# A change to a kernel

A Trainium2 kernel in Tile for eight cores. Each change is traced through the code before it is run; then its result is given, and at the end why.

## The inputs

From the reference program:

~~~python
kernel_name = 'mk_macaron_d2_jaxref_r8_ed6a13'
~~~

The reference program's inputs, by name, type and shape, before any split over the cores:

~~~text
L0_attn_x: bfloat16 [4, 256, 256]
L0_attn_Wq: bfloat16 [2048, 256]
L0_attn_Wk: bfloat16 [512, 256]
L0_attn_Wv: bfloat16 [512, 256]
L0_attn_Wo: bfloat16 [256, 2048]
L0_ffn_w_gate_up: bfloat16 [2048, 256]
L0_ffn_w_down: bfloat16 [256, 1024]
L1_attn_W_qkv: bfloat16 [768, 256]
L1_attn_W_o: bfloat16 [256, 256]
L1_ffn_gate_w: bfloat16 [8, 256]
L1_ffn_w_gate: bfloat16 [8, 256, 176]
L1_ffn_w_up: bfloat16 [8, 256, 176]
L1_ffn_w_down: bfloat16 [8, 176, 256]
L1_ffn_sw_gate: bfloat16 [256, 704]
L1_ffn_sw_up: bfloat16 [256, 704]
L1_ffn_sw_down: bfloat16 [704, 256]
L1_ffn_shared_gate_w: bfloat16 [256, 1]
~~~

## The kernel

This version passes the check below.

~~~python
import numpy as np
import ml_dtypes
from concourse import bass, mybir
from concourse.libnrt import PhysicalAddress
from concourse.replica_groups import get_dma_mask_from_physical, logical_to_physical_core_id
F32 = mybir.dt.float32
BF = mybir.dt.bfloat16
FH = mybir.dt.float16
FR = mybir.dt.float32r
ALU = mybir.AluOpType
ACT = mybir.ActivationFunctionType
AX = mybir.AxisListType
NEG = -1.0e30
TOK = ("core_a", "core_b")
def input_shard_spec():
    return {
        "L0_attn_x": (TOK, "hbm", None),
        "L0_ffn_w_down": (None, "hbm"),
        "L0_attn_Wq": ("hbm", None),
        "L0_attn_Wk": ("hbm", None),
        "L0_attn_Wv": ("hbm", None),
        "L0_attn_Wo": (None, "hbm"),
        "L1_attn_W_o": (None, "hbm"),
    }
def _tables():
    inv0 = 1.0 / 10000.0 ** (np.arange(0, 128, 2, dtype=np.float32) / 128)
    inv1 = 1.0 / 10000.0 ** (np.arange(0, 16, 2, dtype=np.float32) / 16)
    ident = np.eye(128, dtype=np.float32)
    perm0 = np.zeros((128, 128), np.float32)
    for m in range(128):
        if m < 64:
            perm0[m + 64, m] = -1.0
        else:
            perm0[m - 64, m] = 1.0
    perm1 = np.zeros((128, 128), np.float32)
    for m in range(128):
        if m % 2 == 0:
            perm1[m + 1, m] = -1.0
        else:
            perm1[m - 1, m] = 1.0
    rowm = np.zeros((128, 8), np.float32)
    for p in range(128):
        rowm[p, p // 16] = 1.0
    i = np.arange(128)[:, None]
    j = np.arange(128)[None, :]
    tri = np.where(j <= i, 0.0, NEG).astype(np.float32)
    zero = np.zeros((128, 128), np.float32)
    halves = []
    tabs = []
    for half in range(2):
        pos = np.arange(128, dtype=np.float32) + 128 * half
        f0 = np.repeat(inv0, 2)[:, None] * pos[None, :]
        f1 = np.tile(np.repeat(inv1, 2), 8)[:, None] * pos[None, :]
        m0 = tri if half == 0 else zero
        m1 = np.full((128, 128), NEG, np.float32) if half == 0 else zero
        halves.append(np.concatenate(
            [m0, tri, m1], axis=1))
        sp0 = np.roll(np.sin(f0), 64, axis=0)
        tabs.append(np.concatenate([np.cos(f0), sp0, np.cos(f1), np.sin(f1)], axis=1))
    masks = np.concatenate(halves).astype(ml_dtypes.bfloat16)
    tabs = np.concatenate(tabs).astype(np.float32)
    stat = np.concatenate([ident, perm1], axis=1).astype(np.float16)
    statf = np.concatenate([ident, perm0, np.ones((128, 128), np.float32)], axis=1).astype(np.float32)
    return masks, tabs, stat, statf, rowm, ident.astype(ml_dtypes.bfloat16)
def _peer(arm, r):
    lg = arm.logical - arm.logical % 8 + r
    ph = logical_to_physical_core_id(lg, 0, trn_type="TRN2")
    return PhysicalAddress.from_phys(ph), get_dma_mask_from_physical(arm.pa.phys, ph)
def kernel(tc, ins, outs):
    nc = tc.nc
    out = outs[0]
    POOL = mybir.EngineType.Pool
    mask_np, tab_np, stat_np, statf_np, rowm_np, identb_np = _tables()
    identb_d = nc.inline_tensor(identb_np, name="identb_tab")
    mask_d = nc.inline_tensor(mask_np, name="mask_tab")
    tab_d = nc.inline_tensor(tab_np, name="rope_tab")
    statf_d = nc.inline_tensor(statf_np, name="statf_tab")
    stat_d = nc.inline_tensor(stat_np, name="stat_tab")
    rowm_d = nc.inline_tensor(rowm_np, name="rowm_tab")
    with (
        tc.manual_schedule(engines={POOL, mybir.EngineType.SP}),
        tc.tile_pool(name="const", bufs=1) as cp,
        tc.tile_pool(name="wts", bufs=1) as wp,
        tc.tile_pool(name="work", bufs=2) as sp,
        tc.tile_pool(name="small", bufs=4) as mp,
        tc.tile_pool(name="ps", bufs=1, space=bass.MemoryType.PSUM) as pp,
    ):
        def psA(name="A"):
            return pp.tile([128, 512], F32, name=name, tag="A", bufs=3)
        def psB(name="B", dt=F32):
            return pp.tile([128, 512 if dt == F32 else 1024], dt, name=name, tag="B", bufs=3)
        def psC(name="C"):
            return pp.tile([128, 512], F32, name=name, tag="C", bufs=1)
        stat = cp.tile([128, 256], FH, name="stat")
        statf = cp.tile([128, 384], F32, name="statf")
        permr = cp.tile([128, 256], FR, name="permr")
        identb = cp.tile([128, 128], BF, name="identb")
        xin = cp.tile([128, 256], BF, name="xin")
        masks = cp.tile([128, 3 * 128], BF, name="masks")
        tabs = cp.tile([128, 4 * 128], F32, name="tabs")
        rowm = cp.tile([128, 8], F32, name="rowm")
        nGU = wp.tile([128, 8, 256], BF, name="nGU")
        nD = wp.tile([128, 2, 512], BF, name="nD")
        nQ = wp.tile([128, 8, 256], BF, name="nQ")
        nK = wp.tile([128, 2, 256], BF, name="nK")
        nV = wp.tile([128, 2, 256], BF, name="nV")
        nO = wp.tile([128, 2, 1024], BF, name="nO")
        nQKV1 = wp.tile([128, 3, 256], BF, name="nQKV1")
        nO1 = wp.tile([128, 2, 128], BF, name="nO1")
        nGW = wp.tile([8, 256], BF, name="nGW")
        ha = nc.scalar.partition_id() % 2
        nc.sync.dma_start(out=identb[:], in_=identb_d[:, :])
        nc.sync.dma_start(out=xin[:], in_=ins["L0_attn_x"][0])
        gu = ins["L0_ffn_w_gate_up"]
        half = nc.sync.partition_id() % 2
        nc.scalar.dma_start(out=nGU[:, 0:4], in_=gu[bass.ds(ha * 512, 512), :].rearrange("(b p) h -> p b h", p=128))
        nc.sync.dma_start(out=nGU[:, 4:8],
                          in_=gu[bass.ds(half * 512 + 1024, 512), :].rearrange("(b p) h -> p b h", p=128))
        nc.sync.dma_start(out=stat[:], in_=stat_d[:, :])
        nc.sync.dma_start(out=nD[:], in_=ins["L0_ffn_w_down"].rearrange("(b p) i -> p b i", p=128))
        nc.sync.dma_start(out=nK[:], in_=ins["L0_attn_Wk"].rearrange("(b p) h -> p b h", p=128))
        nc.sync.dma_start(out=nV[:], in_=ins["L0_attn_Wv"].rearrange("(b p) h -> p b h", p=128))
        nc.sync.dma_start(out=nQ[:], in_=ins["L0_attn_Wq"].rearrange("(b p) h -> p b h", p=128))
        def touch(dst, src):
            nc.vector.tensor_copy(dst, src)
        def load2():
            nc.sync.dma_start(out=statf[:], in_=statf_d[:, :])
            nc.sync.dma_start(out=tabs[:], in_=tab_d[bass.ds(half * 128, 128), :])
            nc.sync.dma_start(out=masks[:], in_=mask_d[bass.ds(half * 128, 128), :])
        def load2b():
            nc.sync.dma_start(out=nO[:], in_=ins["L0_attn_Wo"].rearrange("(b p) i -> p b i", p=128))
            for i in range(3):
                nc.sync.dma_start(out=nQKV1[:, i, :], in_=ins["L1_attn_W_qkv"][bass.ds(half * 128 + i * 256, 128), :])
            nc.sync.dma_start(out=nO1[:], in_=ins["L1_attn_W_o"].rearrange("(b p) h -> p b h", p=128))
            nc.sync.dma_start(out=nGW[:], in_=ins["L1_ffn_gate_w"][:, :])
            nc.sync.dma_start(out=rowm[:], in_=rowm_d[:, :])
            for k in range(2):
                nc.sync.dma_start(out=sgw[:, k, :], in_=ins["L1_ffn_shared_gate_w"][k * 128:(k + 1) * 128, :])
        wG = wp.tile([128, 2, 2112], BF, name="wG")
        wU = wp.tile([128, 2, 2112], BF, name="wU")
        wD = wp.tile([128, 17, 256], BF, name="wD")
        wR = wp.tile([128, 2, 9], BF, name="wR")
        sgw = wp.tile([128, 2, 1], BF, name="sgw")
        def load3(t, rn, sn):
            for k in range(2):
                nc.sync.dma_start(
                    out=t[:, k, 0:1408].rearrange("p (e i) -> p e i", e=8),
                    in_=ins[rn][:, k * 128:(k + 1) * 128, :].rearrange("e p i -> p e i"))
                nc.sync.dma_start(out=t[:, k, 1408:2112], in_=ins[sn][k * 128:(k + 1) * 128, :])
        def load4():
            nc.sync.dma_start(out=wD[:, 0:11, :],
                              in_=ins["L1_ffn_w_down"].rearrange("e i h -> (e i) h").rearrange("(c p) h -> p c h", p=128))
            sd = ins["L1_ffn_sw_down"]
            nc.sync.dma_start(out=wD[:, 11:16, :], in_=sd[0:640, :].rearrange("(c p) h -> p c h", p=128))
            nc.sync.dma_start(out=wD[0:64, 16, :], in_=sd[640:704, :])
        ident = stat[:, 0:128]
        rot0 = (permr[:, 0:128], permr[:, 128:256])
        rot1 = (ident, stat[:, 128:256])
        identf = statf[:, 0:128]
        ones = statf[:, 256:384]
        tab0 = tabs[:, 0:256].rearrange("p (a t) -> p a t", a=2)
        tab1 = tabs[:, 256:512].rearrange("p (a t) -> p a t", a=2)
        mask0 = masks[:, 0:128]
        mask1 = masks[:, 128:384]
        epsm = cp.tile([128, 1], F32, name="epsm")
        nc.gpsimd.memset(epsm[:], -0.5)
        m1 = wp.tile([128, 3072], BF, name="m1")
        m2 = wp.tile([128, 3072], BF, name="m2")
        m3 = wp.tile([128, 3072], BF, name="m3")
        o1 = wp.tile([128, 3072], BF, name="o1")
        o2 = wp.tile([128, 3072], BF, name="o2")
        o3 = wp.tile([128, 3072], BF, name="o3")
        W1, W2, W3 = (m1, o1), (m2, o2), (m3, o3)
        k0o = wp.tile([128, 512], FR, name="k0o")
        v0o = wp.tile([128, 512], FH, name="v0o")
        kv1 = wp.tile([128, 528], FH, name="kv1")
        kv1o = wp.tile([128, 528], FH, name="kv1o")
        fin = wp.tile([128, 8, 256], BF, name="fin")
        nc.gpsimd.memset(kv1[:], 1.0)
        copy_flip = [0]
        def evac(dst, src, eng=None):
            if eng is None:
                copy_flip[0] ^= 1
                eng = copy_flip[0]
            if eng:
                nc.vector.tensor_copy(dst, src)
            else:
                nc.scalar.copy(dst, src)
        def transpose_into(dst, blocks, eng=None):
            ps = psB("tps", BF)
            for i, b in enumerate(blocks):
                nc.tensor.transpose(ps[:, i * 128:(i + 1) * 128], b, identb[:])
            evac(dst, ps[:, 0:len(blocks) * 128], eng)
        warm_ps = pp.tile([128, 512], F32, name="warm", tag="W", bufs=1)
        zeros = cp.tile([128, 240], BF, name="zeros")
        nc.vector.memset(zeros[:], 0.0)
        nc.vector.memset(fin[:], 0.0)
        for i in range(22):
            nc.tensor.matmul(warm_ps[:, 0:240], lhsT=zeros[:, 0:128], rhs=zeros[:], start=(i == 0), stop=True,
                             skip_group_check=True)
        def warm(src, n):
            for i in range(n):
                nc.tensor.matmul(warm_ps[:, 0:240], lhsT=ident, rhs=src[:, 0:240], start=False, stop=True, skip_group_check=True)
        def preload(fn, after):
            t = mp.tile([128, 1], F32, name="pre")
            nc.scalar.activation(t[:], after, fn)
        with tc.collective(
            replica_groups=[list(range(8))],
            shared_outs=[o1[:], o2[:], o3[:], k0o[:], v0o[:], kv1o[:], fin[:]],
            sems=8,
        ) as cc:
            def to_partner(mine, other, sem):
                for arm in tc.SwitchCoreId([POOL], n=128):
                    me = arm.logical % 8
                    pa, mk = _peer(arm, me ^ 1)
                    cc.remote_dma(other, mine, remote_sem=sem, pid=pa.pnc, routing_id=pa.rid, dma_engine_mask=mk)
                cc.wait_inc(sem, 16, acquire=[other])
            def prep1():
                for hk in range(2):
                    transpose_into(m1[:, hk * 1024:(hk + 1) * 1024],
                                   [nGU[:, b, hk * 128:(hk + 1) * 128] for b in range(8)])
                to_partner(m1[:, 0:2048], o1[:, 0:2048], cc.sems[0])
                transpose_into(m1[:, 2048:3072],
                               [nD[:, b, ic * 128:(ic + 1) * 128] for ic in range(4) for b in range(2)])
                to_partner(m1[:, 2048:3072], o1[:, 2048:3072], cc.sems[7])
                touch(statf[:, 0:1], m1[:, 3071:3072])
                load2()
            def prep2():
                for hk in range(2):
                    transpose_into(m2[:, hk * 1024:(hk + 1) * 1024],
                                   [nQ[:, b, hk * 128:(hk + 1) * 128] for b in range(8)])
                transpose_into(m2[:, 2048:3072],
                               [t[:, b, hk * 128:(hk + 1) * 128] for t in (nK, nV) for hk in range(2) for b in range(2)])
                to_partner(m2[:], o2[:], cc.sems[1])
                touch(nO[:, 0, 0:1], m2[:, 3071:3072])
                load2b()
            def prep3():
                for q in range(2):
                    transpose_into(m3[:, q * 1024:(q + 1) * 1024],
                                   [nO[:, b, hd * 128:(hd + 1) * 128] for hd in range(4 * q, 4 * q + 4) for b in range(2)], 0)
                transpose_into(m3[:, 2048:3072],
                               [nQKV1[:, b, hk * 128:(hk + 1) * 128] for hk in range(2) for b in range(3)]
                               + [nO1[:, b, :] for b in range(2)], 0)
                to_partner(m3[:], o3[:], cc.sems[2])
                touch(wU[:, 0, 0:1], m3[:, 3071:3072])
                load3(wU, "L1_ffn_w_up", "L1_ffn_sw_up")
                load4()
                ps = psB("gwps", BF)
                for k in range(2):
                    nc.tensor.transpose(ps[:, k * 8:(k + 1) * 8], nGW[:, k * 128:(k + 1) * 128], identb[0:8, 0:8])
                for k in range(2):
                    nc.scalar.copy(wR[:, k, 0:8], ps[:, k * 8:(k + 1) * 8])
                    nc.scalar.copy(wR[:, k, 8:9], sgw[:, k, :])
            def stats0(x):
                st = mp.tile([128, 6], F32, name="st")
                mv = mp.tile([128, 2], F32, name="mv")
                nc.vector.bn_stats(st[:], x)
                nc.vector.bn_aggr(mv[:], st[:])
                nm = mp.tile([128, 1], F32, name="nmean")
                nc.vector.tensor_scalar(nm[:], mv[:, 0:1], -1.0, None, ALU.mult)
                ve = mp.tile([128, 1], F32, name="ve")
                nc.gpsimd.tensor_scalar(ve[:], mv[:, 1:2], 1e-5, None, ALU.add)
                r = mp.tile([128, 1], F32, name="r")
                nc.gpsimd.tensor_tensor(r[:], ve[:], epsm[:], ALU.pow)
                return nm, r
            def stats(x, s):
                nm = mp.tile([128, 1], F32, name="nmean")
                nc.vector.tensor_scalar(nm[:], s[:], -1.0 / 256, None, ALU.mult)
                sq = sp.tile([128, 256], F32, name="sq")
                ss = mp.tile([128, 1], F32, name="ss2")
                nc.scalar.activation(sq[:], x, ACT.Square, bias=nm[:], accum_out=ss[:])
                ve = mp.tile([128, 1], F32, name="ve")
                nc.gpsimd.tensor_scalar(ve[:], ss[:], 1.0 / 256, 1e-5, ALU.mult, ALU.add)
                r = mp.tile([128, 1], F32, name="r")
                nc.gpsimd.tensor_tensor(r[:], ve[:], epsm[:], ALU.pow)
                return nm, r
            def residual(ps, c, x):
                xn = sp.tile([128, 256], F32, name="xres", bufs=3)
                s = mp.tile([128, 1], F32, name="xsum")
                nc.vector.scalar_tensor_tensor(xn[:], ps, c, x, ALU.mult, ALU.add, accum_out=s[:])
                return xn, s
            def transposed(xb, lo=None):
                ps = psB("xps", FH)
                srcs = [xb] if lo is None else [xb, lo]
                for i, t in enumerate(srcs):
                    for k in range(2):
                        nc.tensor.transpose(ps[:, (2 * i + k) * 128:(2 * i + k + 1) * 128],
                                            t[:, k * 128:(k + 1) * 128], ident)
                n = 2 * len(srcs)
                xT = sp.tile([128, n, 128], FH, name="xT%d" % n)
                nc.vector.tensor_copy(xT[:].rearrange("p k t -> p (k t)"), ps[:, 0:n * 128])
                return xT
            def centred(x, nm, split=False):
                xb = sp.tile([128, 256], FH, name="xb")
                nc.vector.tensor_scalar(xb[:], x, nm[:], None, ALU.add)
                if not split:
                    return xb, None
                xl = sp.tile([128, 256], FH, name="xl")
                nc.vector.scalar_tensor_tensor(xl[:], x, nm[:], xb[:], ALU.add, ALU.subtract)
                return xb, xl
            def ffn_head(x, nm, r, eye=None):
                xb, _ = centred(x, nm)
                D = sp.tile([128, 128], FH, name="Dx")
                nc.vector.tensor_scalar(D[:], ident if eye is None else eye, r[:], None, ALU.mult)
                px = psB("xps")
                for k in range(2):
                    nc.tensor.matmul(px[:, k * 128:(k + 1) * 128], lhsT=xb[:, k * 128:(k + 1) * 128], rhs=D[:],
                                     start=True, stop=True)
                xT = sp.tile([128, 2, 128], FH, name="xTf")
                nc.vector.tensor_copy(xT[:].rearrange("p k t -> p (k t)"), px[:, 0:256])
                return xT
            def ffn(x, xT, exp_next, mid=None):
                ps_o = psC("ffo")
                hT = sp.tile([128, 8, 128], FH, name="hT")
                for q in range(2):
                    if q == 1 and mid is not None:
                        mid()
                    w = W1[q]
                    ps = [psA("ffg"), psB("ffu")]
                    for u in range(2):
                        for c in range(4):
                            for k in range(2):
                                o = k * 1024 + u * 512 + c * 128
                                nc.tensor.matmul(ps[u][:, c * 128:(c + 1) * 128], lhsT=w[:, o:o + 128],
                                                 rhs=xT[:, k, :], start=(k == 0), stop=(k == 1))
                    sg = sp.tile([128, 512], FH, name="sg")
                    nc.scalar.activation(sg[:], ps[0][:], ACT.Silu)
                    nc.vector.tensor_tensor(hT[:, 4 * q:4 * q + 4, :].rearrange("p c t -> p (c t)"),
                                            ps[1][:], sg[:], ALU.mult)
                if exp_next:
                    preload(ACT.Exp, sg[:, 0:1])
                for ic in range(8):
                    nc.tensor.matmul(ps_o[:, 0:256], lhsT=hT[:, ic, :],
                                     rhs=W1[ic // 4][:, 2048 + (ic % 4) * 256:2048 + (ic % 4 + 1) * 256],
                                     start=(ic == 0), stop=(ic == 7))
                warm(hT[:, 6:8, :].rearrange("p c t -> p (c t)"), 12)
                return residual(ps_o[:, 0:256], 0.5, x)
            def rope_tables(r, tab):
                D = sp.tile([128, 128], F32, name="Dr")
                nc.vector.tensor_scalar(D[:], identf, r[:], None, ALU.mult)
                ps = psB("rb")
                nc.tensor.matmul(ps[:, 0:128], lhsT=ones, rhs=D[:], start=True, stop=True)
                cs = sp.tile([128, 2, 128], F32, name="cs")
                nc.vector.tensor_tensor(cs[:], tab, ps[:, 0:128].unsqueeze(1).to_broadcast([128, 2, 128]), ALU.mult)
                return cs
            def rope(dst, ps, cs, rot, scale, n, dt):
                t = sp.tile([128, 2, n, 128], dt, name="rt%d" % n)
                p3 = ps.rearrange("p (n t) -> p n t", n=n)
                for a in range(2):
                    nc.vector.tensor_tensor(t[:, a], p3, cs[:, a, :].unsqueeze(1).to_broadcast([128, n, 128]), ALU.mult)
                pr = ps
                for a in range(2):
                    nc.tensor.matmul(pr[:, 0:n * 128], lhsT=rot[a], rhs=t[:, a].rearrange("p n t -> p (n t)"),
                                     start=(a == 0), stop=(a == 1))
                nc.scalar.activation(dst, pr[:, 0:n * 128], ACT.Copy, scale=scale)
            def attn0(x, nm, r):
                nc.scalar.copy(permr[:], statf[:, 0:256])
                xT = transposed(*centred(x, nm, True))
                cs = rope_tables(r, tab0)
                kT = sp.tile([128, 512], FR, name="k0", bufs=1)
                vv = sp.tile([128, 512], FH, name="v0", bufs=1)
                ps = psA("k0")
                for g in range(4):
                    for k in range(4):
                        o = 2048 + (k % 2) * 256 + (g % 2) * 128
                        nc.tensor.matmul(ps[:, g * 128:(g + 1) * 128], lhsT=W2[g // 2][:, o:o + 128], rhs=xT[:, k, :],
                                         start=(k == 0), stop=(k == 3))
                rope(kT[:], ps[:], cs, rot0, 1.0, 4, FR)
                to_partner(kT[:], k0o[:], cc.sems[3])
                ps = psA("v0")
                for s in range(2):
                    for k in range(2):
                        o = 2560 + k * 256
                        nc.tensor.matmul(ps[:, s * 256:(s + 1) * 256], lhsT=xT[:, k, :],
                                         rhs=W2[s][:, o:o + 256], start=(k == 0), stop=(k == 1))
                nc.scalar.activation(vv[:], ps[:], ACT.Copy, scale=r[:])
                to_partner(vv[:], v0o[:], cc.sems[6])
                touch(wG[:, 0, 0:2], vv[:, 0:2])
                touch(wG[:, 0, 0:2], kT[:, 0:2])
                load3(wG, "L1_ffn_w_gate", "L1_ffn_sw_gate")
                qT = [sp.tile([128, 4, 128], FR, name="qT%d" % i, bufs=1) for i in range(4)]
                def project(c4):
                    pq = psA("q0")
                    for c in range(4):
                        h = 4 * c4 + c
                        for k in range(4):
                            o = (k % 2) * 1024 + (h % 8) * 128
                            nc.tensor.matmul(pq[:, c * 128:(c + 1) * 128], lhsT=W2[h // 8][:, o:o + 128],
                                             rhs=xT[:, k, :], start=(k == 0), stop=(k == 3))
                    rope(qT[c4][:].rearrange("p c t -> p (c t)"), pq[:], cs, rot0, float(128 ** -0.5), 4, FR)
                ps_o = psC("ao")
                Ss = {}
                def products(u):
                    g = u // 2
                    go = (g + 2) % 4
                    S = Ss[u] = psA("S")
                    for hh in range(2):
                        h = 2 * u + hh
                        q = qT[h // 4][:, h % 4, :]
                        o = hh * 256
                        nc.tensor.matmul(S[:, o:o + 128], lhsT=q, rhs=kT[:, g * 128:(g + 1) * 128],
                                         start=True, stop=True)
                        nc.tensor.matmul(S[:, o + 128:o + 256], lhsT=q, rhs=k0o[:, go * 128:(go + 1) * 128],
                                         start=True, stop=False)
                        nc.tensor.matmul(S[:, o + 128:o + 256], lhsT=ident, rhs=mask0, start=False, stop=True)
                def softmax(u):
                    S = Ss[u]
                    mx = mp.tile([128, 2], F32, name="mx")
                    ss = mp.tile([128, 2], F32, name="ss")
                    P = sp.tile([128, 2, 256], FH, name="P0", bufs=4)
                    s3 = S[:].rearrange("p (h k) -> p h k", h=2)
                    nc.vector.tensor_reduce(mx[:], s3, AX.X, ALU.max, negate=True)
                    for hh in range(2):
                        nc.scalar.activation(P[:, hh, :], s3[:, hh, :], ACT.Exp, bias=mx[:, hh:hh + 1],
                                             accum_out=ss[:, hh:hh + 1])
                    return P, ss
                def scores(u):
                    products(u)
                    return softmax(u)
                st = {}
                def diag(u):
                    rs = mp.tile([128, 2], F32, name="rs")
                    nc.vector.reciprocal(rs[:], ex[u][1][:])
                    Dh = st["D", u] = sp.tile([128, 2, 128], FH, name="Dh", bufs=3)
                    for hh in range(2):
                        nc.vector.tensor_scalar(Dh[:, hh, :], ident, rs[:, hh:hh + 1], None, ALU.mult)
                def flip(u):
                    pt = st["pt", u] = psB("pt")
                    for kb in range(2):
                        for hh in range(2):
                            nc.tensor.matmul(pt[:, kb * 256 + hh * 128:kb * 256 + (hh + 1) * 128],
                                             lhsT=ex[u][0][:, hh, kb * 128:(kb + 1) * 128], rhs=st["D", u][:, hh, :],
                                             start=True, stop=True)
                def flipped(u, split=False):
                    PT = st["PT", u] = sp.tile([128, 512], FH, name="PT0", bufs=3)
                    pt = st["pt", u]
                    if split:
                        nc.scalar.copy(PT[:, 0:256], pt[:, 0:256])
                        nc.vector.tensor_copy(PT[:, 256:512], pt[:, 256:512])
                    else:
                        nc.scalar.copy(PT[:], pt[:])
                def mix(u):
                    g = u // 2
                    go = (g + 2) % 4
                    ot, PT = st["pt", u], st["PT", u]
                    nc.tensor.matmul(ot[:, 0:256], lhsT=vv[:, g * 128:(g + 1) * 128], rhs=PT[:, 0:256],
                                     start=True, stop=False)
                    nc.tensor.matmul(ot[:, 0:256], lhsT=v0o[:, go * 128:(go + 1) * 128], rhs=PT[:, 256:512],
                                     start=False, stop=True)
                def mixed(u, split=False):
                    aT = st["aT", u] = sp.tile([128, 2, 128], FH, name="aT", bufs=3)
                    ot = st["pt", u]
                    if split:
                        nc.vector.tensor_copy(aT[:, 0, :], ot[:, 0:128])
                        nc.scalar.copy(aT[:, 1, :], ot[:, 128:256])
                    else:
                        nc.vector.tensor_copy(aT[:].rearrange("p c t -> p (c t)"), ot[:, 0:256])
                def project_out(u):
                    for hh in range(2):
                        h = 2 * u + hh
                        nc.tensor.matmul(ps_o[:, 0:256], lhsT=st["aT", u][:, hh, :],
                                         rhs=W3[h // 8][:, (h % 8) * 256:(h % 8 + 1) * 256],
                                         start=(h == 0), stop=(h == 15))
                ex = {}
                project(0)
                project(1)
                ex[0] = scores(0)
                project(2)
                prep3()
                ex[1] = scores(1)
                project(3)
                with tc.manual_schedule(engines={mybir.EngineType.PE, mybir.EngineType.DVE,
                                                 mybir.EngineType.Activation}):
                    diag(0)
                    flip(0)
                    products(2)
                    flipped(0)
                    for t in range(2, 8):
                        if t > 2:
                            project_out(t - 3)
                        if t < 7:
                            products(t + 1)
                        ex[t] = softmax(t)
                        diag(t - 1)
                        mix(t - 2)
                        mixed(t - 2)
                        flip(t - 1)
                        flipped(t - 1)
                    project_out(5)
                    warm(ex[6][0][:, 0, :], 5)
                    diag(7)
                    mix(6)
                    flip(7)
                    mixed(6)
                    warm(ex[7][0][:, 0, :], 3)
                    flipped(7, True)
                    project_out(6)
                    mix(7)
                    mixed(7, True)
                    warm(st["aT", 6][:].rearrange("p c t -> p (c t)"), 4)
                    project_out(7)
                    preload(ACT.Silu, st["aT", 7][:, 1, 0:1])
                    warm(st["PT", 7][:, 256:512], 18)
                    res = residual(ps_o[:, 0:256], 1.0, x)
                return res
            def attn1(x, nm, r):
                xT = transposed(centred(x, nm)[0])
                cs = rope_tables(r, tab1)
                kT, v1 = kv1[:, 0:256], kv1[:, 256:528].rearrange("p (h d) -> p h d", d=17)
                def proj(b):
                    ps = psA("qk1")
                    for c in range(2):
                        for k in range(2):
                            o = 2048 + k * 384 + b * 128
                            nc.tensor.matmul(ps[:, c * 128:(c + 1) * 128], lhsT=W3[c][:, o:o + 128], rhs=xT[:, k, :],
                                             start=(k == 0), stop=(k == 1))
                    return ps
                ps = proj(1)
                rope(kT, ps[:, 0:256], cs, rot1, 1.0, 2, FH)
                ps = psA("v1")
                for c in range(2):
                    for k in range(2):
                        o = 2048 + k * 384 + 256
                        nc.tensor.matmul(ps[:, c * 128:(c + 1) * 128], lhsT=xT[:, k, :], rhs=W3[c][:, o:o + 128],
                                         start=(k == 0), stop=(k == 1))
                nc.scalar.activation(v1[:, :, 0:16], ps[:, 0:256].rearrange("p (h d) -> p h d", d=16), ACT.Copy, scale=r[:])
                to_partner(kv1[:], kv1o[:], cc.sems[4])
                ps = proj(0)
                warm(xT[:].rearrange("p k t -> p (k t)"), 10)
                qT = sp.tile([128, 256], FH, name="q1T", bufs=1)
                rope(qT[:], ps[:, 0:256], cs, rot1, 0.25, 2, FH)
                qm = sp.tile([128, 8, 256], FH, name="qm", bufs=1)
                py = psC("y1")
                p17 = py[:, 0:272].rearrange("p (h d) -> p h d", d=17)
                def scores(u):
                    S = psA("S")
                    s3 = S[:].rearrange("p (h k) -> p h k", h=2)
                    if u < 4:
                        for j in (2 * u, 2 * u + 1):
                            nc.vector.tensor_scalar(qm[:, j, :], qT[:], rowm[:, j:j + 1], None, ALU.mult)
                    for hh in range(2):
                        h = 2 * u + hh
                        c, j = h // 8, h % 8
                        o = hh * 256
                        for t, off, cc_ in ((kv1, 0, c), (kv1o, 128, 1 - c)):
                            nc.tensor.matmul(S[:, o + off:o + off + 128], lhsT=qm[:, j, c * 128:(c + 1) * 128],
                                             rhs=t[:, cc_ * 128:(cc_ + 1) * 128], start=True, stop=False)
                            nc.tensor.matmul(S[:, o + off:o + off + 128], lhsT=ident,
                                             rhs=mask1[:, off:off + 128], start=False, stop=True)
                    mx = mp.tile([128, 2], F32, name="mx")
                    P = sp.tile([128, 2, 256], FH, name="P1", bufs=4)
                    nc.vector.tensor_reduce(mx[:], s3, AX.X, ALU.max, negate=True)
                    for hh in range(2):
                        nc.scalar.activation(P[:, hh, :], s3[:, hh, :], ACT.Exp, bias=mx[:, hh:hh + 1])
                    return P
                def values(u, P):
                    pt = psB("pt", FH)
                    for hh in range(2):
                        for kb in range(2):
                            i = hh * 2 + kb
                            nc.tensor.transpose(pt[:, i * 128:(i + 1) * 128], P[:, hh, kb * 128:(kb + 1) * 128], ident)
                    PT = sp.tile([128, 4, 128], FH, name="PT1", bufs=3)
                    evac(PT[:].rearrange("p c t -> p (c t)"), pt[:, 0:512], u % 2 or u > 5)
                    for hh in range(2):
                        h = 2 * u + hh
                        for kb, t, ho in ((0, kv1, h), (1, kv1o, (h + 8) % 16)):
                            nc.tensor.matmul(py[:, h * 17:(h + 1) * 17], lhsT=PT[:, hh * 2 + kb, :],
                                             rhs=t[:, 256 + ho * 17:256 + (ho + 1) * 17], start=(kb == 0), stop=(kb == 1))
                    return PT
                ex = {}
                for u in range(10):
                    if u < 8:
                        P = ex[u] = scores(u)
                    if u > 1:
                        PT = values(u - 2, ex[u - 2])
                preload(ACT.Silu, P[:, 1, 0:1])
                rsa = sp.tile([128, 16], F32, name="rsa", bufs=1)
                nc.vector.reciprocal(rsa[:], p17[:, :, 16])
                yb = sp.tile([128, 256], FH, name="yb")
                nc.vector.tensor_tensor(yb[:].rearrange("p (h d) -> p h d", h=16), p17[:, :, 0:16],
                                        rsa[:].unsqueeze(2).to_broadcast([128, 16, 16]), ALU.mult)
                ps_o = psC("a1o")
                warm(PT[:, 2:4, :].rearrange("p c t -> p (c t)"), 12)
                yT = transposed(yb)
                for k in range(2):
                    nc.tensor.matmul(ps_o[:, 0:256], lhsT=yT[:, k, :], rhs=W3[k][:, 2816:3072],
                                     start=(k == 0), stop=(k == 1))
                warm(yT[:].rearrange("p c t -> p (c t)"), 12)
                return residual(ps_o[:, 0:256], 1.0, x)
            def moe(x, nm, r, last):
                xT = transposed(*centred(x, nm, True))
                pr = psB("rt")
                for k in range(4):
                    nc.tensor.matmul(pr[:, 0:9], lhsT=xT[:, k, :], rhs=wR[:, k % 2, :], start=(k == 0), stop=(k == 3))
                L = mp.tile([128, 9], F32, name="L")
                nc.vector.tensor_scalar(L[:], pr[:, 0:9], r[:], None, ALU.mult)
                m8 = mp.tile([128, 8], F32, name="m8")
                nc.vector.max(m8[:], L[:, 0:8])
                nb = mp.tile([128, 1], F32, name="nb")
                nc.vector.tensor_scalar(nb[:], m8[:, 0:1], m8[:, 1:2], -0.5, ALU.add, ALU.mult)
                th = mp.tile([128, 9], F32, name="th")
                nc.scalar.activation(th[:, 0:8], L[:, 0:8], ACT.Tanh, bias=nb[:])
                nc.scalar.activation(th[:, 8:9], L[:, 8:9], ACT.Tanh, scale=0.5)
                sh = mp.tile([128, 1], F32, name="sh")
                nc.vector.tensor_scalar(sh[:], th[:, 8:9], 1.0, 0.25, ALU.add, ALU.mult)
                qr = mp.tile([128, 1], F32, name="qr")
                nc.vector.tensor_scalar(qr[:], r[:], 0.25, None, ALU.mult)
                cw = mp.tile([128, 8], F32, name="cw")
                nc.vector.tensor_scalar(cw[:], th[:, 0:8], 1.0, qr[:], ALU.add, ALU.mult)
                nc.vector.scalar_tensor_tensor(cw[:], L[:, 0:8], m8[:, 1:2], cw[:], ALU.is_ge, ALU.mult)
                h = sp.tile([128, 2112], FH, name="hmoe", bufs=1)
                hT = sp.tile([128, 17, 128], FH, name="hmT", bufs=1)
                ps_o = psC("mo")
                done = []
                def down(n0, n1):
                    n = n1 - n0
                    ps = psB("hT", FH)
                    full = 0
                    for i in range(n):
                        c = n0 + i
                        w = 64 if c == 16 else 128
                        nc.tensor.transpose(ps[0:w, i * 128:(i + 1) * 128], h[:, c * 128:c * 128 + w], ident)
                        full += w == 128
                    if full:
                        evac(hT[:, n0:n0 + full, :].rearrange("p c t -> p (c t)"), ps[:, 0:full * 128])
                    if full < n:
                        evac(hT[0:64, 16, :], ps[0:64, full * 128:(full + 1) * 128])
                    for i in range(n):
                        c = n0 + i
                        w = 64 if c == 16 else 128
                        done.append(c)
                        nc.tensor.matmul(ps_o[:, 0:256], lhsT=hT[0:w, c, :], rhs=wD[0:w, c, :],
                                         start=(len(done) == 1), stop=(len(done) == 17))
                for j in (4, 5, 0, 1, 2, 3):
                    pg, pu = psA("mg"), psB("mu")
                    for w, p in ((wG, pg), (wU, pu)):
                        for k in range(2):
                            nc.tensor.matmul(p[:, 0:352], lhsT=xT[:, k, :], rhs=w[:, k, j * 352:(j + 1) * 352],
                                             start=(k == 0), stop=(k == 1))
                    sg = sp.tile([128, 352], FH, name="sgm")
                    nc.scalar.activation(sg[:], pg[:, 0:352], ACT.Silu, scale=r[:])
                    if j < 4:
                        for e in range(2):
                            nc.vector.scalar_tensor_tensor(
                                h[:, j * 352 + e * 176:j * 352 + (e + 1) * 176], pu[:, e * 176:(e + 1) * 176],
                                cw[:, 2 * j + e:2 * j + e + 1], sg[:, e * 176:(e + 1) * 176], ALU.mult, ALU.mult)
                    else:
                        hs = sp.tile([128, 352], FH, name="hs")
                        nc.vector.scalar_tensor_tensor(hs[:], pu[:, 0:352], r[:], sg[:], ALU.mult, ALU.mult)
                        nc.vector.tensor_scalar(h[:, j * 352:(j + 1) * 352], hs[:], sh[:], None, ALU.mult)
                    if j == 0:
                        down(11, 17)
                    elif j in (1, 2, 3):
                        down(*((0, 5), (5, 8), (8, 11))[j - 1])
                if not last:
                    preload(ACT.Exp, sg[:, 0:1])
                    warm(hT[:, 14:16, :].rearrange("p c t -> p (c t)"), 12)
                if last:
                    xn = sp.tile([128, 256], BF, name="xfin", bufs=1)
                    nc.vector.tensor_tensor(xn[:], ps_o[:, 0:256], x, ALU.add)
                    return xn
                return residual(ps_o[:, 0:256], 1.0, x)
            preload(ACT.Silu, epsm[:])
            nm, r = stats0(xin[:])
            xT = ffn_head(xin[:], nm, r, identb[:])
            prep1()
            x1, s = ffn(xin[:], xT, True, prep2)
            nm, r = stats(x1[:], s)
            x2, s = attn0(x1[:], nm, r)
            nm, r = stats(x2[:], s)
            x3, s = ffn(x2[:], ffn_head(x2[:], nm, r), False)
            nm, r = stats(x3[:], s)
            x4, s = moe(x3[:], nm, r, False)
            nm, r = stats(x4[:], s)
            x5, s = attn1(x4[:], nm, r)
            nm, r = stats(x5[:], s)
            x6 = moe(x5[:], nm, r, True)
            for arm in tc.SwitchCoreId([POOL], n=128):
                me = arm.logical % 8
                pa, mk = _peer(arm, 0)
                cc.remote_dma(fin[:, me, :], x6[:], remote_sem=cc.sems[5], pid=pa.pnc, routing_id=pa.rid, dma_engine_mask=mk)
                if me == 0:
                    cc.wait_inc(cc.sems[5], 96, acquire=[fin[:]])
            nc.sync.dma_start(out=out.rearrange("b (h p) f -> p (b h) f", p=128), in_=fin[:])
~~~

## The check

Each version is built for the chip and then run in the instruction-level simulator with its race detector on. The run must end, and the outputs must be finite and agree with the reference within bounds. A version can fail by a data race, a semaphore race, a deadlock, NaN or inf, wrong values, a read of memory that it has not written, or a refusal by the build. The simulator fills memory that was never written with NaN and refuses most reads of bytes that still belong to an earlier tile. Tile gives a tile its slot at its first write; tiles of one tag take their slots in the order in which the code first writes them, while other ready work may be reordered; a deadlock over slots is found when the kernel is built. The race detector takes semaphore waits and drains, with what follows from them, as order. Queue order serves between TensorE's matmuls and transposes, except in the row-tile case below; on another engine it does not order a compute instruction's write after an earlier compute instruction's read, whatever the distance. It also counts as data races, when nothing orders them, two engines on one PSUM bank and 32-partition quadrant, reads included; two matmuls from different row tiles of one tiling mode into one bank and quadrant; and two Pool instructions in which different Q7 cores both read or both write the same 16 partitions, the cores being counted from each operand's start partition. A wait on an engine's compute instruction covers its earlier compute instructions. Most reads of SBUF or PSUM bytes last written under another tensor's name are refused, padding included.

## Change 1, to the kernel above

~~~diff
--- before.py
+++ after.py
@@ -431,14 +431,10 @@
                             nc.tensor.matmul(pt[:, kb * 256 + hh * 128:kb * 256 + (hh + 1) * 128],
                                              lhsT=ex[u][0][:, hh, kb * 128:(kb + 1) * 128], rhs=st["D", u][:, hh, :],
                                              start=True, stop=True)
-                def flipped(u, split=False):
+                def flipped(u):
                     PT = st["PT", u] = sp.tile([128, 512], FH, name="PT0", bufs=3)
                     pt = st["pt", u]
-                    if split:
-                        nc.scalar.copy(PT[:, 0:256], pt[:, 0:256])
-                        nc.vector.tensor_copy(PT[:, 256:512], pt[:, 256:512])
-                    else:
-                        nc.scalar.copy(PT[:], pt[:])
+                    nc.scalar.copy(PT[:], pt[:])
                 def mix(u):
                     g = u // 2
                     go = (g + 2) % 4
@@ -447,14 +443,10 @@
                                      start=True, stop=False)
                     nc.tensor.matmul(ot[:, 0:256], lhsT=v0o[:, go * 128:(go + 1) * 128], rhs=PT[:, 256:512],
                                      start=False, stop=True)
-                def mixed(u, split=False):
+                def mixed(u):
                     aT = st["aT", u] = sp.tile([128, 2, 128], FH, name="aT", bufs=3)
                     ot = st["pt", u]
-                    if split:
-                        nc.vector.tensor_copy(aT[:, 0, :], ot[:, 0:128])
-                        nc.scalar.copy(aT[:, 1, :], ot[:, 128:256])
-                    else:
-                        nc.vector.tensor_copy(aT[:].rearrange("p c t -> p (c t)"), ot[:, 0:256])
+                    nc.vector.tensor_copy(aT[:].rearrange("p c t -> p (c t)"), ot[:, 0:256])
                 def project_out(u):
                     for hh in range(2):
                         h = 2 * u + hh
@@ -476,10 +468,10 @@
                     products(2)
                     flipped(0)
                     for t in range(2, 8):
+                        if t < 7:
+                            products(t + 1)
                         if t > 2:
                             project_out(t - 3)
-                        if t < 7:
-                            products(t + 1)
                         ex[t] = softmax(t)
                         diag(t - 1)
                         mix(t - 2)
@@ -487,20 +479,34 @@
                         flip(t - 1)
                         flipped(t - 1)
                     project_out(5)
-                    warm(ex[6][0][:, 0, :], 5)
+                    warm(ex[6][0][:, 0, :], 2)
                     diag(7)
                     mix(6)
-                    flip(7)
+                    last = [psB("l0"), psA("l1")]
+                    for kb in range(2):
+                        for hh in range(2):
+                            nc.tensor.matmul(last[kb][:, hh * 128:(hh + 1) * 128],
+                                             lhsT=ex[7][0][:, hh, kb * 128:(kb + 1) * 128], rhs=st["D", 7][:, hh, :],
+                                             start=True, stop=True)
                     mixed(6)
-                    warm(ex[7][0][:, 0, :], 3)
-                    flipped(7, True)
+                    PT = [sp.tile([128, 256], FH, name="PT%d" % kb, bufs=1) for kb in range(2)]
+                    nc.scalar.copy(PT[0][:], last[0][:, 0:256])
+                    nc.vector.tensor_copy(PT[1][:], last[1][:, 0:256])
                     project_out(6)
-                    mix(7)
-                    mixed(7, True)
-                    warm(st["aT", 6][:].rearrange("p c t -> p (c t)"), 4)
-                    project_out(7)
-                    preload(ACT.Silu, st["aT", 7][:, 1, 0:1])
-                    warm(st["PT", 7][:, 256:512], 18)
+                    warm(ex[7][0][:, 0, :], 1)
+                    for hh in range(2):
+                        for kb, v in ((0, vv[:, 384:512]), (1, v0o[:, 128:256])):
+                            nc.tensor.matmul(last[hh][:, 256:384], lhsT=v, rhs=PT[kb][:, hh * 128:(hh + 1) * 128],
+                                             start=(kb == 0), stop=(kb == 1))
+                    aT = [sp.tile([128, 128], FH, name="aT%d" % hh, bufs=1) for hh in range(2)]
+                    nc.vector.tensor_copy(aT[0][:], last[0][:, 256:384])
+                    nc.scalar.copy(aT[1][:], last[1][:, 256:384])
+                    warm(st["aT", 6][:].rearrange("p c t -> p (c t)"), 2)
+                    for hh in range(2):
+                        nc.tensor.matmul(ps_o[:, 0:256], lhsT=aT[hh][:], rhs=W3[1][:, (6 + hh) * 256:(7 + hh) * 256],
+                                         start=False, stop=(hh == 1))
+                    preload(ACT.Silu, aT[1][:, 0:1])
+                    warm(PT[1][:], 18)
                     res = residual(ps_o[:, 0:256], 1.0, x)
                 return res
             def attn1(x, nm, r):
~~~

### Trace

**Step 1. Hunks in order.**
- `flipped`: loses `split`; tag `PT0`, [128,512] FH, bufs=3, read from `pt` by ScalarE.
- `mixed`: loses `split`; tag `aT`, bufs=3, read by VectorE.
- Loop `t = 2..7`: `products(t + 1)` (tag A bank) now precedes `project_out(t - 3)` (tag C bank).
- Tail: three of the four warm counts fall. `flip(7)`, `flipped(7, True)`, `mix(7)`, `mixed(7, True)` and `project_out(7)` become inline code over `last = [psB("l0"), psA("l1")]`. New SBUF tiles are `PT0`, `PT1` ([128,256] FH, bufs=1) and `aT0`, `aT1` ([128,128] FH, bufs=1). No semaphore is touched.

**Step 2. Removed `split` paths.** Does any caller still pass a second argument? The remaining calls are `flipped(0)`, `flipped(t - 1)`, `mixed(t - 2)` and `mixed(6)`. All use one argument and always took the else branch.

**Step 3. Loop swap and tag A.** The section has a manual schedule on PE, DVE and Activation, so each queue follows the code. Tag A has three slots, and the sequence of first writes near the section is S1, q0 of `project(3)`, S2, S3, S4, S5, S6, S7.
- At t=2, `products(3)` takes the slot of S1. Its readers are in `softmax(1)`, issued before the section.
- At t=3, `products(4)` takes the slot of the last q0, whose final reader is the ScalarE copy in `rope`, issued in `project(3)`. `project_out(0)` follows and needs `aT` 0, written by `mixed(0)` at t=2.
- At t=4, `products(5)` takes the slot of S2, read by `softmax(2)` at t=2.
- At t=6, `products(7)` takes the slot of S4, read at t=4.
- At t=7 there is no products; `project_out(4)` uses `aT` 4 from t=6.

Every wait points to something earlier on all three queues, so moving products up makes no cycle. `products` uses no output of `project_out`, and the C bank is separate from the A banks.

**Step 4. Slots for `l0` and `l1`.** After S7 the A slots hold S5, S6 and S7. `l1` takes that of S5, last read by the exponentials of `softmax(5)` at t=5. Tag B holds pt4, pt5 and pt6 after `flip(6)`; `l0` takes the slot of pt4, last read in `mixed(4)` at t=6. pt6 survives, so `mix(6)` and `mixed(6)` still find their bank. One more tag A tile shifts later slots, with later users waiting on the reads of `l1`.

**Step 5. First four matmuls of the tail.** `last[kb][:, hh * 128:(hh + 1) * 128]` gets keys-by-queries from `ex[7][0][:, hh, kb...]` times `D` 7. `diag(7)` writes `st["D", 7]` before them, using `ex[7]` from t=7. All four have `start=True, stop=True`. Within one bank the second start clears written-bits, not data, and nothing accumulates on those columns. Columns 0 to 255 of both tiles are written.

**Step 6. Evacuation.** ScalarE copies `last[0][:, 0:256]` to `PT[0]`; VectorE copies `last[1][:, 0:256]` to `PT[1]`. Could the engines collide? They read two separate PSUM tiles, hence two banks. `mixed(6)` reads a third.

**Step 7. Tail mix in the same banks.** The hh=0 pair writes `last[0][:, 256:384]`. Can it meet ScalarE's read of that bank? Its first matmul reads `PT[0]`, ScalarE's output, so it waits for the copy. The second reads `PT[1]`, VectorE's output, so by the time hh=1 writes `last[1]` VectorE's read has ended too. The Trainium skill's PSUM page gives collisions per bank and quadrant; none remains here. `start=(kb == 0)` clears a bank whose columns 0 to 255 are already evacuated, and the kb=1 matmul accumulates before anything else starts there.

VectorE then reads `last[0][:, 256:384]` while PE may still write `last[1]`: different banks. ScalarE reads `last[1][:, 256:384]` after the hh=1 stop.

**Step 8. Indices.** For u=7, g=3 and go=1, so `vv[:, 384:512]` and `v0o[:, 128:256]` agree with the old `mix`. kb=0 pairs with own keys and kb=1 with the partner's. Heads 14 and 15 use `W3[1]` at (6+hh)*256, matching `(h % 8) * 256`. `start=False` continues the group opened at h==0; nothing else is issued into the C bank, and `stop` falls on hh=1. `project_out(6)` stays ahead of it and is preceded by `mixed(6)`.

**Step 9. Tag names.** `name="PT%d"` gives `PT0`, already the name in `flipped` with bufs=3, and `PT1`, also used in `attn1` with [128,4,128] and bufs=3. Does sharing hurt? Unequal shapes on one tag are sized to the largest. With three `PT0` slots, the new tile displaces PT of u=4, last read by `mix(4)`. With one slot, it would wait for `mix(6)`, earlier on PE; in the loop `flipped(t - 1)` would wait for `mix(t - 2)`, also earlier in that trip. For `PT1` in `attn1`, the first copy would wait at most for the tail's reads of `PT[1]` and each later copy for the previous `values` matmuls, and the `warm` there reads only the final PT. No count between one and three makes a cycle. Whether the builder objects to unequal `bufs` on one tag is not visible in the printed lines.

**Step 10. New reads and shapes.** `warm` reads 240 columns: `ex[7][0][:, 0, :]` has 256, `PT[1][:]` 256, and the `aT` 6 view 256. All are written beforehand, in FH like `ident`. `preload(ACT.Silu, aT[1][:, 0:1])` reads ScalarE's own copy, whose ordering Tile generates. `aT0` and `aT1` are new names, each written fully before its projection. Every new matmul has 128 partitions and at most 256 columns. SBUF grows by at most about 1.5 KiB per partition.

**Step 11. Weighing.** The arithmetic is the old tail over two banks. The riskiest access is the PE write to `last[hh][:, 256:384]` beside the other engines' reads, closed by `rhs=PT[kb][:, hh * 128:(hh + 1) * 128]`. The residual doubt is the repeated `PT0`/`PT1` name with another `bufs`. The forecast is a pass.

Verdict before the run: it passes the check (chance of passing: 82 in 100).

### Result

The version was refused by the build.

~~~text
AssertionError: In a pool, same tags must have the same bufs, align_bytes and offset, but bufs 1 != 3 or align_bytes 32 != 32 or offset None != None for PT0
~~~

## Trying a fix

Step 9 found this: with no `tag=`, `name="PT%d"` with `bufs=1` (the message's 1) meets `flipped`'s `PT0` with `bufs=3` (its 3) in the pool `work`. `PT1` would likewise meet `attn1`'s 3. Names used nowhere else cure both; `aT0` and `aT1` are free already.

~~~diff
--- before.py
+++ after.py
@@ -490,5 +490,5 @@
                                              start=True, stop=True)
                     mixed(6)
-                    PT = [sp.tile([128, 256], FH, name="PT%d" % kb, bufs=1) for kb in range(2)]
+                    PT = [sp.tile([128, 256], FH, name="PTlast%d" % kb, bufs=1) for kb in range(2)]
                     nc.scalar.copy(PT[0][:], last[0][:, 0:256])
                     nc.vector.tensor_copy(PT[1][:], last[1][:, 0:256])
~~~

`PTlast0` and `PTlast1` share a tag with no other tile, so the bufs comparison has nothing to refuse. Each is first written once, so a single slot cannot block. Together they take 1 KiB per partition, well within the room left. The remaining risk is a fault in the new tail or in the moved `products` that the refusal hid; the slot and bank orders recounted from the code show none. Chance of passing: 90 in 100.

The patched version passed the check.

The pass confirms that the two tag names were the only fault the check found; the version was not run on a chip. The patch cures the fault. It adds no order and keeps the whole change, giving up only the slot space that shared tags would have saved. Asking for `bufs=3` on the new pair, as `flipped` and `attn1` do, would also make the counts agree, but it was not run. The clash on `PT1` was never run alone, so it rests on the code.

## Why change 1 failed

Within one pool, tiles of one tag must agree in `bufs`, `align_bytes` and `offset`. The rule comes from the build's own assertion, and in this kernel a tile given no `tag=` takes its name as its tag. The unequal widths, 512 and 256, are not what is refused. Before the change the tail called `flipped(7, True)`, so each `PT0` tile came from one line with one count.

On a chip. The build refuses this version, so no program exists and nothing reaches a chip.

The trace in hindsight. Step 9 went wrong. It found both repeated names, then weighed the unequal shapes and whether some slot count between one and three makes a cycle, as if a tag could be requested with two different counts and the pool would pick one. It left the builder's objection as "not visible in the printed lines", and step 11 kept it only as a residual doubt. The printed code showed the contradiction: one pool, one name, no explicit tag and two counts. One tag shares one set of slots, so both counts cannot hold.

In step 4, the sentence that one more tag A tile shifts later slots was not put to the test by the refused version; the patched version keeps that allocation and passes. Steps 5 to 8 describe accesses that the patch leaves in place, and the patched version passes with them.

To carry over. When a change adds a pool tile, find its tag, expanding a name built by formatting, and look for it among the tags of the same pool: a tag reused with a different `bufs`, `align_bytes` or `offset` is refused by the build, whatever the slot order would allow.
